# A change to a kernel

A Trainium2 kernel in Tile for eight cores. Each change is traced through the code before it is run; then its result is given, and at the end why.

## The inputs

From the reference program:

~~~python
kernel_name = 'mk_adaln_d1_jaxref_r8_2682d9'
_drawn_inputs = setup_float32
def setup_float32(seed: int=0):
    np.random.seed(seed)
    _w = jnp.asarray
    def _L0_attn_setup():
        import jax, jax.numpy as jnp
        import numpy as np
        DIM_IN, DIM_K, DIM_V, NH = (128, 128, 128, 16)
        DK, DV = (DIM_K // NH, DIM_V // NH)
        key = jax.random.key(0)
        kx, kq, kk, kv = jax.random.split(key, 4)
        x = jax.random.normal(kx, (4, 256, DIM_IN), dtype=jnp.float32)
        Wq = jax.random.normal(kq, (DIM_K, DIM_IN), dtype=jnp.float32) / np.sqrt(DIM_IN)
        Wk = jax.random.normal(kk, (DK, DIM_IN), dtype=jnp.float32) / np.sqrt(DIM_IN)
        Wv = jax.random.normal(kv, (DV, DIM_IN), dtype=jnp.float32) / np.sqrt(DIM_IN)
        return {'x': x, 'Wq': Wq, 'Wk': Wk, 'Wv': Wv}
    _L0_attn_in = _L0_attn_setup()
    def _L0_ffn_setup():
        import jax, jax.numpy as jnp
        import numpy as np
        TOP_K = 2
        key = jax.random.key(0)
        ks = jax.random.split(key, 6)
        B, T, H, E, F = (2, 256, 128, 8, 512)
        s = 0.02
        return {'hidden_states': jax.random.normal(ks[0], (B, T, H), dtype=jnp.float32), 'router_w': jax.random.normal(ks[1], (E, H), dtype=jnp.float32) * s, 'w1': jax.random.normal(ks[2], (E, F, H), dtype=jnp.float32) * s, 'b1': jax.random.normal(ks[3], (E, F), dtype=jnp.float32) * s, 'w2': jax.random.normal(ks[4], (E, H, F), dtype=jnp.float32) * s, 'b2': jax.random.normal(ks[5], (E, H), dtype=jnp.float32) * s}
    _L0_ffn_in = _L0_ffn_setup()
    _L0_c = _w((lambda *s: np.random.randn(*s).astype(np.float32) * 0.05)(8, 128))
    _L0_wmod = _w((lambda *s: np.random.randn(*s).astype(np.float32) * 0.05)(128, 6 * 128) * 128 ** (-0.5))
    _d = {'L0_attn_x': _L0_attn_in['x'], 'L0_attn_Wq': _L0_attn_in['Wq'], 'L0_attn_Wk': _L0_attn_in['Wk'], 'L0_attn_Wv': _L0_attn_in['Wv'], 'L0_ffn_router_w': _L0_ffn_in['router_w'], 'L0_ffn_w1': _L0_ffn_in['w1'], 'L0_ffn_b1': _L0_ffn_in['b1'], 'L0_ffn_w2': _L0_ffn_in['w2'], 'L0_ffn_b2': _L0_ffn_in['b2'], 'L0_c': _L0_c, 'L0_wmod': _L0_wmod}
    _x0 = _d['L0_attn_x']
    _d['L0_attn_x'] = jax.random.normal(jax.random.fold_in(jax.random.key(0), 1), (8, 512, 128), dtype=_x0.dtype)
    del _x0
    return _d
def setup_float32(seed=0):
    import zlib
    import numpy as np
    out = dict(_drawn_inputs(seed))
    spreads = {}
    factors = {'L0_ffn_router_w': 6.366,
     'L0_ffn_w1': 6.052,
     'L0_ffn_b1': 8.0,
     'L0_ffn_w2': 5.951,
     'L0_ffn_b2': 8.0}
    for name, (base, spread) in spreads.items():
        noise = np.random.default_rng([zlib.crc32(name.encode()), seed]).standard_normal(out[name].shape)
        drawn = base * np.exp(spread * noise) if base else spread * noise
        out[name] = jnp.asarray(drawn.astype(out[name].dtype))
    for name, factor in factors.items():
        out[name] = (out[name] * factor).astype(out[name].dtype)
    return out
def setup_inputs():
    return {k: jnp.asarray(v).astype(jnp.bfloat16) for k, v in setup_float32(0).items()}
~~~

## The kernel

This version passes the check below.

~~~python
import dataclasses
from contextlib import ExitStack, nullcontext
from concourse import mybir
import concourse.bass as bass
from concourse.masks import make_identity
from concourse.replica_groups import get_cc_xor_peer_info
AF = mybir.ActivationFunctionType
ALU = mybir.AluOpType
BF = mybir.dt.bfloat16
F32 = mybir.dt.float32
I32 = mybir.dt.int32
U32 = mybir.dt.uint32
SCALE = 8.0 ** -0.5
EPS = 1e-5
BOUND = 70.0
def input_shard_spec():
    cores = ("core_a", "core_b", "hbm")
    return {"L0_attn_x": (cores, None, None), "L0_c": (cores, None)}
def kernel(tc, ins, outs):
    nc = tc.nc
    out = outs[0]
    with (
        tc.tile_pool(name="const", bufs=1) as cp,
        tc.tile_pool(name="work", bufs=1) as wp,
        tc.tile_pool(name="pp", bufs=6) as pp,
        tc.tile_pool(name="dp", bufs=1, space=bass.MemoryType.DRAM) as dp,
        tc.tile_pool(name="ps_av", bufs=1, space=bass.MemoryType.PSUM) as ps_av,
        tc.tile_pool(name="ps_mm", bufs=1, space=bass.MemoryType.PSUM) as ps_mm,
    ):
        def mm_tile():
            return ps_mm.tile([128, 512], F32, name="mm")
        def av_tile():
            return ps_av.tile([128, 512], F32, name="av")
        sc_stack = ExitStack()
        ps_sc = sc_stack.enter_context(tc.tile_pool(name="ps_sc", bufs=3, space=bass.MemoryType.PSUM))
        def sc_tile():
            return ps_sc.tile([128, 1024], F32, name="sc")
        def body(stack):
            nc.scalar.preload_act_table_set("natural_log_exp_and_others")
            xt = cp.tile([128, 4, 128], BF, name="xt")
            x_d = ins["L0_attn_x"][0]
            nc.sync.dma_start(out=xt[:, 0:2, :], in_=x_d[0:256, :].rearrange("(p t) d -> p t d", t=2))
            c_col = cp.tile([128, 1], BF, name="c_col")
            nc.sync.dma_start(out=c_col[:], in_=ins["L0_c"][0:1, :].rearrange("o p -> p o"))
            wmod = cp.tile([128, 768], BF, name="wmod")
            nc.sync.dma_start(out=wmod[:], in_=ins["L0_wmod"][:, :])
            nc.sync.dma_start(out=xt[:, 2:4, :], in_=x_d[256:512, :].rearrange("(t p) d -> p t d", t=2))
            wk = cp.tile([8, 128], BF, name="wk")
            nc.sync.dma_start(out=wk[:], in_=ins["L0_attn_Wk"][:, :])
            wq = cp.tile([128, 128], BF, name="wq")
            nc.sync.dma_start(out=wq[:], in_=ins["L0_attn_Wq"][:, :])
            wv = cp.tile([8, 128], BF, name="wv")
            nc.sync.dma_start(out=wv[:], in_=ins["L0_attn_Wv"][:, :])
            rw = cp.tile([8, 128], BF, name="rw")
            nc.sync.dma_start(out=rw[:], in_=ins["L0_ffn_router_w"][:, :])
            b2n = cp.tile([8, 128], BF, name="b2n")
            nc.sync.dma_start(out=b2n[:], in_=ins["L0_ffn_b2"][:, :])
            w1t0 = cp.tile([128, 8, 512], BF, name="w1t0")
            w2t0 = cp.tile([128, 4, 8, 128], BF, name="w2t0")
            b1z = cp.tile([128, 8, 512], BF, name="b1z")
            ident = cp.tile([128, 128], BF, name="ident")
            make_identity(nc, ident[:])
            wqT = cp.tile([128, 152], BF, name="wqT")
            nc.gpsimd.memset(wqT[:, 128:152], 0.0)
            wkT = cp.tile([128, 128], BF, name="wkT")
            nc.gpsimd.memset(wkT[:], 0.0)
            vz = cp.tile([128, 4, 48], BF, name="vz")
            nc.gpsimd.memset(vz[:], 0.0)
            nc.gpsimd.memset(vz[:, :, 24:25], 1.0)
            epsc = cp.tile([128, 1], F32, name="epsc")
            nc.gpsimd.memset(epsc[:], EPS)
            identf = cp.tile([128, 128], F32, name="identf")
            nc.gpsimd.tensor_copy(identf[:], ident[:])
            mhalf = cp.tile([128, 2], F32, name="mhalf")
            nc.gpsimd.memset(mhalf[:], -0.5)
            iot = cp.tile([128, 8], F32, name="iot")
            nc.gpsimd.iota(iot[:], pattern=[[1, 8]], base=0, channel_multiplier=0, allow_small_or_imprecise_dtypes=True)
            pidx = cp.tile([128, 1], I32, name="pidx")
            nc.gpsimd.iota(pidx[:], pattern=[[1, 1]], base=0, channel_multiplier=1)
            econ = cp.tile([128, 128], F32, name="econ")
            nc.gpsimd.affine_select(econ[:], identf[:], pattern=[[0, 128]], compare_op=ALU.not_equal, fill=-1.0, base=-127, channel_multiplier=1)
            nc.gpsimd.memset(econ[:, 127:128], 0.0)
            onesf = cp.tile([128, 128], F32, name="onesf")
            nc.gpsimd.memset(onesf[:], 1.0)
            xn2f = [wp.tile([128, 2, 128], F32, name=f"xn2f{h}") for h in range(2)]
            wb = [wp.tile([128, 2, 128], BF, name=f"wb{h}") for h in range(2)]
            for h in range(2):
                nc.gpsimd.memset(xn2f[h][:, :, 127:128], 1.0)
                nc.gpsimd.memset(wb[h][:], 0.0)
            ones16 = cp.tile([128, 32], BF, name="ones16")
            nc.gpsimd.memset(ones16[:], 1.0)
            nc.gpsimd.affine_select(ones16[:, 0:16], ones16[:, 0:16], pattern=[[-8, 16]], compare_op=ALU.is_ge, fill=0.0, base=0, channel_multiplier=1)
            nc.gpsimd.affine_select(ones16[:, 0:16], ones16[:, 0:16], pattern=[[8, 16]], compare_op=ALU.is_ge, fill=0.0, base=7, channel_multiplier=-1)
            b2r = cp.tile([128, 128], BF, name="b2r")
            nc.gpsimd.memset(b2r[:], 0.0)
            nc.gpsimd.memset(b1z[:].rearrange("p e f -> p (e f)").bitcast(F32), 0.0)
            w1r = ins["L0_ffn_w1"].rearrange("e f z -> (e f) z")
            w1o = w1t0[:].rearrange("p e f -> p (e f)").unsqueeze(1)
            for i in range(2):
                nc.sync.dma_start_transpose(out=w1o[:, :, 2048 * i:2048 * i + 2048], in_=w1r[2048 * i:2048 * i + 2048, :])
            w2r = ins["L0_ffn_w2"].rearrange("e h f -> (e h) f")
            w2o = w2t0[:].rearrange("p t e h -> p t (e h)")
            for i in range(2):
                nc.sync.dma_start_transpose(out=w2o[:, :, 512 * i:512 * i + 512], in_=w2r[512 * i:512 * i + 512, :])
            nc.sync.dma_start(out=b1z[127:128, :, :], in_=ins["L0_ffn_b1"].rearrange("(o e) f -> o e f", o=1))
            wg16 = cp.tile([128, 2, 128], BF, name="wg16")
            for a in range(2):
                base = wmod[:, 256 + 16 * a:256 + 16 * a + 128]
                nc.gpsimd.tensor_copy(
                    wg16[:, a, :].rearrange("p (g h d) -> p g h d", g=4, h=2),
                    dataclasses.replace(base, ap=[base.ap[0], [32, 4], [8, 2], [1, 16]]))
            mv = wp.tile([128, 4, 2], F32, name="mv1")
            rs1 = wp.tile([128, 4], F32, name="rs1")
            lnv = wp.tile([128, 4], F32, name="lnv")
            xn = wp.tile([128, 4, 128], BF, name="xn")
            hT = wp.tile([128, 512], BF, name="hT")
            kT = wp.tile([128, 512], BF, name="kT")
            qall = wp.tile([128, 4, 512], BF, name="qall")
            qT = [qall[:, j, :] for j in range(4)]
            def stats(t):
                st = wp.tile([128, 6], F32, name=f"st1{t}")
                nc.vector.bn_stats(st[:], xt[:, t, :])
                return st
            def rstd(a):
                s = slice(2 * a, 2 * a + 2)
                nc.scalar.activation(lnv[:, s], mv[:, s, 1], AF.Ln, bias=epsc[:])
                nc.scalar.activation(rs1[:, s], lnv[:, s], AF.Exp, scale=-0.5)
            def norm(t):
                nc.vector.tensor_scalar(xn[:, t, :], xt[:, t, :], mv[:, t, 0:1], rs1[:, t:t + 1], op0=ALU.subtract, op1=ALU.mult)
            def spin(o, n):
                nc.tensor.matmul(o[:, 0:n], lhsT=warm[:, 0:128], rhs=warm[:, 0:n], start=True, stop=True)
            def proj(o, w, half):
                nc.tensor.matmul(o, lhsT=w, rhs=hT[:, 256 * half:256 * half + 256], start=True, stop=True)
            def wqv(j):
                return wqT[:, 8 * j:8 * j + 128]
            with tc.manual_schedule(engines={mybir.EngineType.DVE}):
                warm = cp.tile([128, 512], BF, name="warm")
                nc.vector.memset(warm[:], 0.0)
                pj = sc_tile()
                for i in range(14):
                    spin(pj[:], 256)
                st = [stats(t) for t in range(2)]
                nc_ = wp.tile([128, 1], F32, name="nc_")
                nc.vector.tensor_scalar(nc_[:], c_col[:], -1.0, 80.0, op0=ALU.mult, op1=ALU.min)
                for t in range(2):
                    nc.vector.bn_aggr(mv[:, t, :], st[t][:])
                ec = wp.tile([128, 1], F32, name="ec")
                nc.scalar.activation(ec[:], nc_[:], AF.Exp)
                rstd(0)
                ec1 = wp.tile([128, 1], F32, name="ec1")
                nc.vector.tensor_scalar(ec1[:], ec[:], 1.0, None, op0=ALU.add)
                rc = wp.tile([128, 1], F32, name="rc")
                nc.vector.reciprocal(rc[:], ec1[:])
                sc = wp.tile([128, 1], BF, name="sc")
                nc.vector.tensor_tensor(sc[:], rc[:], c_col[:], op=ALU.mult)
                for t in range(2):
                    norm(t)
                pm, pw = mm_tile(), av_tile()
                pwb = pw[:].bitcast(BF)
                for i in range(2):
                    nc.tensor.matmul(pm[:, i:i + 1], lhsT=wmod[:, 128 * i:128 * i + 128], rhs=sc[:], start=True, stop=True)
                sa = cp.tile([128, 1], F32, name="sa")
                ca1 = cp.tile([128, 1], F32, name="ca1")
                nc.vector.tensor_scalar(ca1[:], pm[:, 1:2], 1.0, None, op0=ALU.add)
                nc.vector.tensor_copy(sa[:], pm[:, 0:1])
                pt = [sc_tile(), sc_tile()]
                def xpose(a):
                    ptb = pt[a][:].bitcast(BF)
                    for k in range(2):
                        nc.tensor.transpose(ptb[:, 128 * k:128 * k + 128], xn[:, 2 * a + k, :], ident[:])
                def modul(a):
                    ptb = pt[a][:].bitcast(BF)
                    nc.vector.tensor_scalar(hT[:, 256 * a:256 * a + 256], ptb[:, 0:256], ca1[:], sa[:], op0=ALU.mult, op1=ALU.add)
                spin(pt[0][:], 256)
                xpose(0)
                nc.tensor.transpose(pwb[:, 128:136], wk[:], ident[0:8, 0:8])
                nc.tensor.transpose(pwb[:, 0:128], wq[:], ident[:])
                nc.scalar.copy(
                    wkT[:].rearrange("p (g d) -> p g d", g=4)[:, :, 0:8],
                    pwb[:, 128:136].unsqueeze(1).to_broadcast([128, 4, 8]),
                )
                nc.scalar.copy(wqT[:, 0:128], pwb[:, 0:128])
                st = [stats(t) for t in (2, 3)]
                modul(0)
                for t in range(2):
                    nc.vector.bn_aggr(mv[:, 2 + t, :], st[t][:])
                rstd(1)
                pk, pq = mm_tile(), av_tile()
                for i in range(2):
                    spin(pt[1][:], 256)
                proj(pk[:, 0:256], wkT[:], 0)
                proj(pq[:, 0:256], wqv(0), 0)
                for i in range(4):
                    spin(pt[1][:], 256)
                nc.vector.tensor_copy(kT[:, 0:256], pk[:, 0:256])
                nc.scalar.copy(qT[0][:, 0:256], pq[:, 0:256])
                for t in range(2):
                    norm(2 + t)
            pexp = {}
            def scores_mm(u, tl):
                half, j, ktp = u // 8, (u % 8) // 2, u % 2
                return [
                    lambda k=k, g=g: nc.tensor.matmul(
                        tl[g // 2][:, 512 * (g % 2) + 256 * k:512 * (g % 2) + 256 * k + 256],
                        lhsT=kT[32 * g:32 * g + 32, 128 * (2 * ktp + k):128 * (2 * ktp + k) + 128],
                        rhs=qT[j][32 * g:32 * g + 32, 256 * half:256 * half + 256],
                        start=True, stop=True)
                    for k in range(2) for g in range(4)]
            def scores(u):
                tl = [sc_tile(), sc_tile()]
                for f in scores_mm(u, tl):
                    f()
                pexp[u] = [pp.tile([128, 1024], BF, name="p") for _ in range(2)]
                for gp in range(2):
                    nc.scalar.activation(pexp[u][gp][:], tl[gp][:], AF.Exp, scale=SCALE)
            def av_mm(u, pav, ps):
                j, ktp = (u % 8) // 2, u % 2
                a, hh = divmod(j, 2)
                return [
                    lambda kt=kt, g=g: nc.tensor.matmul(
                        pav[32 * g:32 * g + 32, 256 * a:256 * a + 256],
                        lhsT=vz[:, kt, 16 - 16 * hh:48 - 16 * hh],
                        rhs=ps[g // 2][:, 512 * (g % 2) + 256 * (kt % 2):512 * (g % 2) + 256 * (kt % 2) + 256],
                        start=(hh == 0 and kt == 0), stop=(hh == 1 and kt == 3),
                        skip_group_check=True,
                        tile_position=(0, 32 * g))
                    for kt in (2 * ktp, 2 * ktp + 1) for g in range(4)]
            def av(u, pav):
                for f in av_mm(u, pav, pexp.pop(u)):
                    f()
            sqs = [wp.tile([128, 512], BF, name=f"sq{i}") for i in range(2)]
            nmx = wp.tile([128, 2], F32, name="nmx")
            def t_square():
                for i, t in enumerate((qT[0], kT[:])):
                    nc.gpsimd.tensor_tensor(sqs[i][:], t, t, op=ALU.mult)
            def t_norms(o):
                for t in range(4):
                    for i in range(2):
                        nc.tensor.matmul(o[:, 32 * t + 16 * i:32 * t + 16 * i + 16], lhsT=sqs[i][:, 128 * t:128 * t + 128], rhs=ones16[:, 16 * i:16 * i + 16], start=True, stop=True)
            def t_norms_max(o):
                v = o.rearrange("p (t i h) -> p i t h", t=4, i=2)
                for i in range(2):
                    nc.vector.tensor_reduce(nmx[:, i:i + 1], v[:, i, :, :], axis=mybir.AxisListType.XY, op=ALU.max)
            def t_flag():
                p = mm_tile()
                spin(p, 512)
                for i in range(2):
                    nc.tensor.matmul(p[0:1, 128 * i:128 * i + 128], lhsT=nmx[:, i:i + 1], rhs=identf[:], start=True, stop=True)
                top = wp.tile([1, 2], F32, name="top")
                nc.vector.tensor_reduce(top[:].unsqueeze(2), p[0:1, 0:256].rearrange("p (i t) -> p i t", i=2), axis=mybir.AxisListType.X, op=ALU.max)
                qk = wp.tile([1, 1], F32, name="qk")
                nc.vector.tensor_tensor(qk[:], top[:, 0:1], top[:, 1:2], op=ALU.mult)
                unsafe = wp.tile([1, 1], I32, name="unsafe")
                nc.vector.tensor_scalar(unsafe[:], qk[:], 4.0 * (BOUND / SCALE) ** 2, 0.0, op0=ALU.is_le, op1=ALU.is_equal)
                return unsafe
            def t_load(unsafe):
                engs = [mybir.EngineType.PE, mybir.EngineType.Activation, mybir.EngineType.DVE]
                flag = nc.values_load(unsafe[0:1, 0:1], engines=engs, min_val=0, max_val=1, skip_runtime_bounds_check_because="it is the result of a comparison")
                return flag
            sT, sV, sA = [tc.alloc_semaphore(n) for n in ("guard_pe", "guard_dve", "guard_act")]
            low = cp.tile([128, 1], F32, name="low")
            one8 = cp.tile([128, 1], F32, name="one8")
            nm = cp.tile([128, 128], BF, name="nm")
            nc.gpsimd.memset(nm[:], 0.0)
            tmod = cp.tile([128, 1], I32, name="tmod")
            nc.gpsimd.iota(tmod[:], pattern=[[1, 1]], base=0, channel_multiplier=1)
            def t_masks():
                nc.vector.tensor_scalar(tmod[:], pidx[:], 31, None, op0=ALU.bitwise_and)
                nc.vector.tensor_scalar(low[:], tmod[:], 8, None, op0=ALU.is_lt)
                nc.vector.tensor_scalar(one8[:], tmod[:], 8, None, op0=ALU.is_equal)
            def guard(flag, pav):
                with tc.If(flag > 0):
                    tl, mt = [sc_tile(), sc_tile()], mm_tile()
                    pt = [pp.tile([128, 1024], BF, name="p") for _ in range(2)]
                    rm = wp.tile([128, 4], F32, name="rm")
                    kz = wp.tile([128, 4, 512], BF, name="kz")
                    vw = wp.tile([128, 4, 240], BF, name="vw")
                    ptb = mt[:].bitcast(BF)[:, 0:128]
                    qf_ = qall[:].rearrange("p j q -> p (j q)")
                    vwf = vw[:].rearrange("p k d -> p (k d)")
                    kzf = kz[:].rearrange("p g k -> p (g k)")
                    rows = [slice(32 * g, 32 * g + 32) for g in range(4)]
                    with tc.tile_critical(sync_engine=mybir.EngineType.DVE):
                        te, ve, ae = nc.tensor, nc.vector, nc.scalar
                        with te.Fori(0, 16) as n:
                            te.wait_ge(sV, n * 4 + 8)
                            for g in range(4):
                                te.matmul(tl[g // 2][:, 512 * (g % 2):512 * (g % 2) + 512], lhsT=qf_[:, bass.ds(n * 128, 128)], rhs=kz[:, g, :], start=True, stop=True).then_inc(sT, 1)
                            te.wait_ge(sV, n * 4 + 11)
                            te.transpose(ptb, nm[:], ident[:]).then_inc(sT, 1)
                        te.wait_ge(sV, 77)
                        def score(kcol, qcol):
                            for k in range(2):
                                for g in range(4):
                                    o = 512 * (g % 2) + 256 * k
                                    te.matmul(tl[g // 2][:, o:o + 256], lhsT=kzf[:, bass.ds(kcol + (128 * k + 512 * g), 128)], rhs=qf_[:, bass.ds(qcol, 256)], start=True, stop=True).then_inc(sT, 1)
                        with te.Fori(0, 2) as a, te.Fori(0, 2) as hh, te.Fori(0, 2) as ktp:
                            done = a * 8 + hh * 4 + ktp * 2
                            te.wait_ge(sA, done)
                            score(ktp * 256, a * 1024 + hh * 512)
                            te.wait_ge(sA, done + 2)
                            for k in range(2):
                                for g in range(4):
                                    o = 512 * (g % 2) + 256 * k
                                    te.matmul(pav[:, bass.ds(a * 256, 256)], lhsT=vwf[:, bass.ds(ktp * 480 + (240 * k + 112 - 32 * g) - hh * 16, 128)], rhs=pt[g // 2][:, o:o + 256], start=False, stop=False, skip_group_check=True).then_inc(sT, 1)
                        for i in range(2):
                            te.wait_ge(sA, 16 + 2 * i)
                            score(256 * i, 256)
                        def spread():
                            for g in range(4):
                                ve.tensor_copy(kz[rows[g], g, :], kT[rows[g], :]).then_inc(sV, 1)
                        ve.memset(kz[:], 0.0).then_inc(sV, 1)
                        ve.memset(vw[:], 0.0).then_inc(sV, 1)
                        ve.memset(pav[:, 0:512], 0.0).then_inc(sV, 1)
                        ve.wait_ge(sV, 3)
                        spread()
                        ve.tensor_copy(vw[:, :, 112:121], vz[:, :, 16:25]).then_inc(sV, 1)
                        with ve.Fori(0, 16) as n:
                            ve.wait_ge(sT, n * 5 + 4)
                            for i in range(2):
                                ve.tensor_reduce(rm[:, 2 * i:2 * i + 2], tl[i][:].rearrange("p (a b) -> p a b", a=2), axis=mybir.AxisListType.X, op=ALU.max).then_inc(sV, 1)
                            ve.wait_ge(sV, n * 4 + 10)
                            ve.tensor_scalar(nm[:].rearrange("p (g d) -> p g d", g=4)[:, :, 8:9], rm[:].unsqueeze(2), -1.0, None, op0=ALU.mult).then_inc(sV, 1)
                            ve.wait_ge(sT, n * 5 + 5)
                            q_ = qf_[:, bass.ds(n * 128, 128)]
                            ve.scalar_tensor_tensor(q_, q_, low[:], ptb, op0=ALU.mult, op1=ALU.add).then_inc(sV, 1)
                        ve.wait_ge(sV, 72)
                        ve.tensor_scalar(kT[:], kT[:], one8[:], None, op0=ALU.add).then_inc(sV, 1)
                        ve.wait_ge(sV, 73)
                        spread()
                        with ae.Fori(0, 8) as i:
                            ae.wait_ge(sT, i * 16 + 88)
                            for gp in range(2):
                                ae.activation(pt[gp][:], tl[gp][:], AF.Exp, scale=SCALE).then_inc(sA, 1)
                        for i in range(2):
                            ae.wait_ge(sT, 80 + 128 + 8 * i + 8)
                            for gp in range(2):
                                ae.activation(pexp[8 + i][gp][:], tl[gp][:], AF.Exp, scale=SCALE).then_inc(sA, 1)
            gate16 = cp.tile([128, 2], F32, name="gate16")
            gbc = cp.tile([128, 1], F32, name="gbc")
            cb1 = cp.tile([128, 1], F32, name="cb1")
            sb_ = cp.tile([128, 1], F32, name="sb_")
            qb = cp.tile([128, 128], BF, name="qb")
            qf = cp.tile([128, 128], F32, name="qf")
            dgb = cp.tile([128, 128], F32, name="dgb")
            gbB = cp.tile([128, 128], F32, name="gbB")
            rwT = cp.tile([128, 8], F32, name="rwT")
            rwQ = cp.tile([128, 8], F32, name="rwQ")
            w1T = cp.tile([128, 8, 512], BF, name="w1T")
            w2T = cp.tile([128, 8, 4, 128], BF, name="w2T")
            def t_k1q1():
                p = mm_tile()
                proj(p[:, 0:256], wkT[:], 1)
                pw2 = av_tile()
                nc.tensor.transpose(pw2[:].bitcast(BF)[:, 0:8], wv[:], ident[0:8, 0:8])
                proj(pw2[:, 256:512], wqv(1), 0)
                nc.vector.tensor_copy(kT[:, 256:512], p[:, 0:256])
                nc.vector.tensor_copy(wvT[:], pw2[:].bitcast(BF)[:, 0:8])
                nc.vector.tensor_copy(qT[1][:, 0:256], pw2[:, 256:512])
            wvT = cp.tile([128, 8], BF, name="wvT")
            def t_vq2():
                p = mm_tile()
                spin(p, 256)
                spin(p, 256)
                for kt in range(4):
                    nc.tensor.matmul(p[:, 8 * kt:8 * kt + 8], lhsT=hT[:, 128 * kt:128 * kt + 128], rhs=wvT[:], start=True, stop=True)
                proj(p[:, 256:512], wqv(2), 0)
                nc.vector.tensor_copy(vz[:, :, 16:24], p[:, 0:32].rearrange("p (k d) -> p k d", k=4))
                nc.vector.tensor_copy(qT[2][:, 0:256], p[:, 256:512])
            def t_q3mod():
                p = mm_tile()
                spin(p, 512)
                spin(p, 256)
                proj(p[:, 0:256], wqv(3), 0)
                pb = p[:].bitcast(BF)
                nc.tensor.transpose(pb[:, 512:520], rw[:], ident[0:8, 0:8])
                for a in range(2):
                    nc.tensor.matmul(p[:, 384 + a:385 + a], lhsT=wg16[:, a, :], rhs=sc[:], start=True, stop=True)
                for o, i in ((2, 5), (3, 3), (4, 4)):
                    nc.tensor.matmul(p[:, 384 + o:385 + o], lhsT=wmod[:, 128 * i:128 * i + 128], rhs=sc[:], start=True, stop=True)
                nc.vector.tensor_copy(qT[3][:, 0:256], p[:, 0:256])
                nc.vector.tensor_copy(rwT[:], pb[:, 512:520])
                p = p[:, 384:389]
                md = wp.tile([128, 5], F32, name="md")
                nc.vector.tensor_copy(md[:], p[:, 0:5])
                nc.vector.tensor_scalar(cb1[:], md[:, 4:5], 1.0, None, op0=ALU.add)
                g3 = md[:, 0:3]
                sgn = wp.tile([128, 3], F32, name="sgn")
                nc.vector.tensor_scalar(sgn[:], g3, 0.0, 2.0, op0=ALU.is_ge, op1=ALU.mult)
                ngm = wp.tile([128, 3], F32, name="ngm")
                nc.vector.tensor_scalar(ngm[:], g3, -1.0, 0.25, op0=ALU.mult, op1=ALU.max)
                mag = wp.tile([128, 3], F32, name="mag")
                nc.vector.tensor_tensor(mag[:], g3, ngm[:], op=ALU.max)
                gt = wp.tile([128, 3], F32, name="gt")
                nc.vector.scalar_tensor_tensor(gt[:], sgn[:], -1.0, mag[:], op0=ALU.add, op1=ALU.mult)
                pm8 = wp.tile([128, 1], I32, name="pm8")
                nc.vector.tensor_scalar(pm8[:], pidx[:], 8, None, op0=ALU.bitwise_and)
                msk = wp.tile([128, 1], F32, name="msk")
                nc.vector.tensor_scalar(msk[:], pm8[:], 0, None, op0=ALU.is_equal)
                gm = wp.tile([128, 2], F32, name="gm")
                nc.vector.tensor_scalar(gm[:], gt[:, 0:2], 1.0, msk[:], op0=ALU.subtract, op1=ALU.mult)
                nc.vector.tensor_scalar(gate16[:], gm[:], 1.0, None, op0=ALU.add)
                nc.vector.tensor_copy(gbc[:], gt[:, 2:3])
                nc.vector.tensor_copy(sb_[:], md[:, 3:4])
                nc.vector.tensor_scalar(qf[:], econ[:], cb1[:], None, op0=ALU.mult)
                nc.vector.tensor_copy(qf[:, 127:128], sb_[:])
                nc.vector.tensor_copy(qb[:], qf[:])
                nc.vector.tensor_scalar(dgb[:], identf[:], gbc[:], None, op0=ALU.mult)
            def t_q4(j):
                p = mm_tile()
                spin(p, 512)
                proj(p[:, 0:256], wqv(j), 1)
                proj(p[:, 256:512], wqv(j + 1), 1)
                nc.vector.tensor_copy(qT[j][:, 256:512], p[:, 0:256])
                nc.vector.tensor_copy(qT[j + 1][:, 256:512], p[:, 256:512])
            def t_gbrw():
                p = mm_tile()
                spin(p, 256)
                nc.tensor.matmul(p[:, 0:128], lhsT=onesf[:], rhs=dgb[:], start=True, stop=True)
                nc.tensor.matmul(p[:, 128:136], lhsT=qf[:], rhs=rwT[:], start=True, stop=True)
                t_norms(p[:, 256:384])
                nc.vector.tensor_copy(gbB[:], p[:, 0:128])
                nc.vector.tensor_copy(rwQ[:], p[:, 128:136])
                t_norms_max(p[:, 256:384])
                nc.vector.tensor_tensor(b2r[0:8, :], b2n[:], gbB[0:8, :], op=ALU.mult)
            def t_w2(e):
                nc.gpsimd.tensor_tensor(
                    w2T[:, e, :, :], w2t0[:, :, e, :],
                    gbB[:].unsqueeze(1).to_broadcast([128, 4, 128]), op=ALU.mult)
            def t_w1(e, p=None, c0=0, c1=512, o=0):
                if p is None:
                    p = mm_tile()[:]
                    spin(p, 512)
                nc.tensor.matmul(p[:, o:o + c1 - c0], lhsT=qb[:], rhs=w1t0[:, e, c0:c1], start=True, stop=True)
                return lambda: nc.vector.tensor_tensor(w1T[:, e, c0:c1], p[:, o:o + c1 - c0], b1z[:, e, c0:c1], op=ALU.add)
            accS = [wp.tile([128, 2, 256], BF, name=f"accS{h}") for h in range(2)]
            x1 = [wp.tile([128, 2, 128], F32, name=f"x1{h}") for h in range(2)]
            xTb = [wp.tile([128, 256], BF, name=f"xTb{h}") for h in range(2)]
            xTf = [wp.tile([128, 256], F32, name=f"xTf{h}") for h in range(2)]
            acc = [wp.tile([128, 2, 128], F32, name=f"acc{h}") for h in range(2)]
            wts = [wp.tile([128, 2, 8], F32, name=f"wts{h}") for h in range(2)]
            def post_evac(h, pav, a):
                nc.vector.tensor_scalar(accS[h][:, a, :], pav[:, 256 * a:256 * a + 256], gate16[:, a:a + 1], None, op0=ALU.mult)
            def post1(h, pt):
                pb = pt.bitcast(BF)[:, 0:512]
                pv = pb.rearrange("p (t g a q) -> p t g a q", t=2, g=4, a=2)
                for t in range(2):
                    for a in range(2):
                        nc.tensor.transpose(pv[:, t, :, a, :], accS[h][:, a, 128 * t:128 * t + 128], ident[:])
                ph = pb.rearrange("p (s q) -> p s q", q=16)
                rec = wp.tile([128, 32], F32, name=f"rec{h}")
                nc.vector.reciprocal(rec[:].unsqueeze(2), ph[:, :, 8:9])
                at = wp.tile([128, 32, 8], F32, name=f"at{h}")
                nc.vector.tensor_tensor(at[:], ph[:, :, 0:8], rec[:].unsqueeze(2).to_broadcast([128, 32, 8]), op=ALU.mult)
                nc.vector.tensor_tensor(
                    x1[h][:].rearrange("p a b -> p (a b)"), at[:].rearrange("p a b -> p (a b)"),
                    xt[:, 2 * h:2 * h + 2, :].rearrange("p a b -> p (a b)"), op=ALU.add)
                mv2 = wp.tile([128, 2, 2], F32, name=f"mv2{h}")
                for t in range(2):
                    st = wp.tile([128, 6], F32, name=f"st2{h}{t}")
                    nc.vector.bn_stats(st[:], x1[h][:, t, :])
                    nc.vector.bn_aggr(mv2[:, t, :], st[:])
                ve = wp.tile([128, 2], F32, name=f"ve{h}")
                nc.vector.tensor_scalar(ve[:], mv2[:, :, 1], EPS, None, op0=ALU.add)
                rs = wp.tile([128, 2], F32, name=f"rs2{h}")
                nc.gpsimd.tensor_tensor(rs[:], ve[:], mhalf[:], op=ALU.pow)
                for t in range(2):
                    nc.vector.tensor_scalar(xn2f[h][:, t, 0:127], x1[h][:, t, 0:127], mv2[:, t, 0:1], rs[:, t:t + 1], op0=ALU.subtract, op1=ALU.mult)
            def post2(h, pt):
                for t in range(2):
                    nc.tensor.transpose(pt[:, 128 * t:128 * t + 128], xn2f[h][:, t, :], identf[:])
                nc.vector.tensor_copy(xTb[h][:], pt[:, 0:256])
                nc.vector.tensor_copy(xTf[h][:], pt[:, 0:256])
            def post3(h, pt, use_exp):
                for t in range(2):
                    nc.tensor.matmul(pt[:, 8 * t:8 * t + 8], lhsT=xTf[h][:, 128 * t:128 * t + 128], rhs=rwQ[:], start=True, stop=True)
                lg = pt[:, 0:16].rearrange("p (a b) -> p a b", a=2)
                mx = wp.tile([128, 2, 8], F32, name=f"mx{h}")
                ix = wp.tile([128, 2, 8], U32, name=f"ix{h}")
                for t in range(2):
                    nc.vector.max_with_indices(mx[:, t, :], ix[:, t, :], lg[:, t, :])
                df = wp.tile([128, 2], F32, name=f"df{h}")
                nc.vector.tensor_tensor(df[:].unsqueeze(2), mx[:, :, 1:2], mx[:, :, 0:1], op=ALU.subtract)
                ixf = wp.tile([128, 2, 8], F32, name=f"ixf{h}")
                nc.vector.tensor_copy(ixf[:].rearrange("p a b -> p (a b)"), ix[:].rearrange("p a b -> p (a b)"))
                w01 = wp.tile([128, 2, 2], F32, name=f"w01{h}")
                tw = wp.tile([128, 2], F32, name=f"tw{h}")
                if use_exp:
                    nc.scalar.activation(tw[:], df[:], AF.Exp)
                    e1 = wp.tile([128, 2], F32, name=f"e1{h}")
                    nc.vector.tensor_scalar(e1[:], tw[:], 1.0, None, op0=ALU.add)
                    nc.vector.reciprocal(w01[:, :, 0], e1[:])
                    nc.vector.tensor_tensor(w01[:, :, 1], w01[:, :, 0], tw[:], op=ALU.mult)
                else:
                    nc.scalar.activation(tw[:], df[:], AF.Tanh, scale=0.5)
                    nc.vector.tensor_scalar(w01[:, :, 0], tw[:], -0.5, 0.5, op0=ALU.mult, op1=ALU.add)
                    nc.vector.tensor_scalar(w01[:, :, 1], tw[:], 0.5, 0.5, op0=ALU.mult, op1=ALU.add)
                ws = []
                for k in range(2):
                    eq = wp.tile([128, 2, 8], F32, name=f"eq{h}_{k}")
                    nc.vector.tensor_tensor(
                        eq[:], iot[:].unsqueeze(1).to_broadcast([128, 2, 8]),
                        ixf[:, :, k:k + 1].to_broadcast([128, 2, 8]), op=ALU.is_equal)
                    wk = wp.tile([128, 2, 8], F32, name=f"wk{h}_{k}")
                    nc.vector.tensor_tensor(wk[:], eq[:], w01[:, :, k:k + 1].to_broadcast([128, 2, 8]), op=ALU.mult)
                    ws.append(wk)
                nc.vector.tensor_tensor(wts[h][:], ws[0][:], ws[1][:], op=ALU.add)
                nc.vector.tensor_copy(wb[h][:, :, 0:8], wts[h][:])
            wbT = [wp.tile([128, 256], BF, name=f"wbT{h}") for h in range(2)]
            def post4(h, pt):
                ptb = pt.bitcast(BF)
                for t in range(2):
                    nc.tensor.transpose(ptb[:, 128 * t:128 * t + 128], wb[h][:, t, :], ident[:])
                nc.vector.tensor_copy(wbT[h][:], ptb[:, 0:256])
            def post5(h, pt):
                for t in range(2):
                    nc.tensor.matmul(pt[:, 128 * t:128 * t + 128], lhsT=wbT[h][:, 128 * t:128 * t + 128], rhs=b2r[:], start=True, stop=True)
                if h == 0:
                    nc.vector.tensor_tensor(acc[h][:].rearrange("p a b -> p (a b)"), pt[:, 0:256], x1[h][:].rearrange("p a b -> p (a b)"), op=ALU.add)
                else:
                    nc.vector.tensor_tensor(acc[h][:, 0, :], pt[:, 0:128], acc[h][:, 0, :], op=ALU.add)
                    nc.vector.tensor_tensor(acc[h][:, 1, :], pt[:, 128:256], x1[h][:, 1, :], op=ALU.add)
            pavs = {}
            def spun(n):
                p = mm_tile()
                for i in range(n):
                    spin(p, 512)
                return p[:]
            def do_w1(e):
                t_w1(e)()
            def with_w1(n, e, half, f):
                p = spun(n)
                ev = t_w1(e, p, 256 * half, 256 * half + 256, 256)
                f(p)
                ev()
            misc = {
                1: [t_q3mod],
                2: [lambda: t_q4(0), t_square],
                3: [lambda: t_q4(2)],
                4: [t_gbrw, t_masks],
                5: [lambda: open_cc(), lambda: flags.append(t_flag())],
                6: [lambda: flags.append(t_load(flags.pop())), lambda: do_w1(0)],
                7: [lambda: do_w1(1)],
                8: [lambda: guard(flags[0], pavs[0]), lambda: post_evac(0, pavs[0], 0), lambda: post_evac(0, pavs[0], 1), lambda: do_w1(2)],
                9: [lambda: with_w1(1, 3, 0, lambda p: post1(0, p))],
                10: [lambda: do_w1(4)],
                11: [lambda: do_w1(5)],
                12: [lambda: with_w1(1, 3, 1, lambda p: post2(0, p))],
                13: [lambda: with_w1(1, 7, 0, lambda p: post3(0, p, True))],
                14: [lambda: do_w1(6)],
                15: [lambda: with_w1(1, 7, 1, lambda p: post4(0, p))],
            }
            for e in range(8):
                misc[5 + e].append(lambda e=e: t_w2(e))
            parts = [(0, 2), (2, 3), (3, 4)]
            ev = [cp.tile([128, 8, 256], BF, name="ev0")]
            ev += [dp.tile([8, 128, 128], BF, name=f"ev{k}") for k in (1, 2)]
            nc.gpsimd.memset(ev[0][:].rearrange("p a b -> p (a b)").bitcast(F32), 0.0)
            for k in (1, 2):
                nc.sync.dma_start(out=ev[k][:].flatten().rearrange("(p x) -> p x", p=128), in_=ev[0][:].rearrange("p a b -> p (a b)")[:, 0:1024])
            ccs = []
            def open_cc():
                ccs.append(stack.enter_context(tc.collective(replica_groups=[list(range(8))], shared_outs=[e_[:] for e_ in ev], sems=3)))
            def deliver(i):
                cc = ccs[0]
                lo, hi = parts[i]
                for arm in tc.SwitchCoreId([mybir.EngineType.Pool], n=128):
                    r = arm.logical % 8
                    base = arm.logical - r
                    if r == 0:
                        if i == 0:
                            cc.wait_entry_barrier(synchronizes=[e_[:] for e_ in ev])
                        tot = 0
                        for s in range(1, 8):
                            tot += bin(get_cc_xor_peer_info(base + s, s).peer_dma_mask).count("1")
                        cc.wait_inc(cc.sems[i], tot, acquire=[ev[i][:]])
                    else:
                        peer = get_cc_xor_peer_info(arm.logical, r)
                        cc.remote_dma(
                            ev[0][:, r, :] if i == 0 else ev[i][r, :, :], outb[:, lo:hi, :].rearrange("p a b -> p (a b)"),
                            remote_sem=cc.sems[i], pid=peer.peer_pid, routing_id=peer.peer_routing_id, dma_engine_mask=peer.peer_dma_mask)
                if i == 0:
                    o = out[:, 0:256, :].rearrange("r (p t) d -> p r (t d)", t=2)
                    nc.sync.dma_start(out=o[:, 0, :], in_=outb[:, 0:2, :].rearrange("p t d -> p (t d)"))
                    nc.sync.dma_start(out=o[:, 1:8, :], in_=ev[0][:, 1:8, :])
                else:
                    rows = slice(128 + 128 * i, 256 + 128 * i)
                    nc.sync.dma_start(out=out[0, rows, :], in_=outb[:, lo, :])
                    nc.sync.dma_start(out=out[1:8, rows, :], in_=ev[i][1:8, :, :])
            flags = []
            scores(0)
            xpose(1)
            modul(1)
            t_k1q1()
            for u in range(16):
                if u + 1 < 16:
                    scores(u + 1)
                if u == 0:
                    t_vq2()
                if u >= 1:
                    h = (u - 1) // 8
                    if h not in pavs:
                        pavs[h] = av_tile()[:]
                    av(u - 1, pavs[h])
                with tc.manual_schedule(engines={mybir.EngineType.DVE}) if 5 <= u <= 8 else nullcontext():
                    for f in misc.get(u, []):
                        f()
            nc.scalar.preload_act_table_set("gelu_and_others")
            sc_stack.close()
            ps_h = stack.enter_context(tc.tile_pool(name="ps_h", bufs=6, space=bass.MemoryType.PSUM, reuse_waits="tile"))
            def h_tile():
                return ps_h.tile([128, 512], F32, name="h")
            outb = cp.tile([128, 4, 128], BF, name="outb")
            aseq = [(0, 0, 2, e, 2 * k, 2) for e in range(8) for k in range(2)]
            aseq += [(1, t, t + 1, e, 0, 4) for t in range(2) for e in range(8)]
            bseq = [(0, 0, 2, e) for e in range(8)] + [(1, t, t + 1, e) for t in range(2) for e in range(8)]
            ges = {}
            nb = [0]
            def moe_a(h, lo, hi, e, f0, nf):
                n = 128 * (hi - lo)
                ph = h_tile()
                for k in range(nf):
                    ft = f0 + k
                    nc.tensor.matmul(ph[:, n * k:n * k + n], lhsT=w1T[:, e, 128 * ft:128 * ft + 128], rhs=xTb[h][:, 128 * lo:128 * hi], start=True, stop=True)
                g_ = pp.tile([128, 512], BF, name="g", bufs=8)
                nc.scalar.activation(g_[:], ph[:], AF.Gelu)
                for k in range(nf):
                    for t in range(lo, hi):
                        ges[(h, t, e, f0 + k)] = g_[:, n * k + 128 * (t - lo):n * k + 128 * (t - lo) + 128]
            def moe_b(h, lo, hi, e):
                po = ((mm_tile, av_tile, h_tile)[nb[0] % (2 if h == 0 else 3)]())[:]
                nb[0] += 1
                for t in range(lo, hi):
                    for ft in range(4):
                        nc.tensor.matmul(po[:, 128 * t:128 * t + 128], lhsT=ges.pop((h, t, e, ft)), rhs=w2T[:, e, ft, :], start=(ft == 0), stop=(ft == 3))
                for t in range(lo, hi):
                    dst = outb[:, 2 * h + t, :] if e == 7 else acc[h][:, t, :]
                    src = x1 if (h, t, e) == (1, 0, 0) else acc
                    nc.vector.scalar_tensor_tensor(dst, po[:, 128 * t:128 * t + 128], wts[h][:, t, e:e + 1], src[h][:, t, :], op0=ALU.mult, op1=ALU.add)
            ai = [0]
            def upto(n):
                while ai[0] <= n and ai[0] < len(aseq):
                    moe_a(*aseq[ai[0]])
                    ai[0] += 1
            av(15, pavs[1])
            post_evac(1, pavs[1], 0)
            post_evac(1, pavs[1], 1)
            upto(2)
            post5(0, h_tile()[:])
            upto(3)
            post1(1, h_tile()[:])
            upto(4)
            before = {
                4: [lambda: post2(1, h_tile()[:])],
                5: [lambda: post3(1, h_tile()[:], False)],
                9: [lambda: post4(1, h_tile()[:])],
                11: [lambda: post5(1, h_tile()[:])],
            }
            for i, bs in enumerate(bseq):
                upto(2 * i + 4 if i < 8 else i + 10)
                for f in before.get(i, []):
                    f()
                moe_b(*bs)
                if i in (7, 15, 23):
                    deliver((i - 7) // 8)
        with ExitStack() as stack, tc.manual_schedule(engines={mybir.EngineType.PE, mybir.EngineType.Activation, mybir.EngineType.Pool}):
            body(stack)
~~~

## The check

Each version is built for the chip and then run in the instruction-level simulator with its race detector on. The run must end, and the outputs must be finite and agree with the reference within bounds. A version can fail by a data race, a semaphore race, a deadlock, NaN or inf, wrong values, a read of memory that it has not written, or a refusal by the build. The simulator fills memory that was never written with NaN and refuses most reads of bytes that still belong to an earlier tile. Tile gives a tile its slot at its first write; tiles of one tag take their slots in the order in which the code first writes them, while other ready work may be reordered; a deadlock over slots is found when the kernel is built. The race detector takes semaphore waits and drains, with what follows from them, as order. Queue order serves between TensorE's matmuls and transposes, except in the row-tile case below; on another engine it does not order a compute instruction's write after an earlier compute instruction's read, whatever the distance. It also counts as data races, when nothing orders them, two engines on one PSUM bank and 32-partition quadrant, reads included; two matmuls from different row tiles of one tiling mode into one bank and quadrant; and two Pool instructions in which different Q7 cores both read or both write the same 16 partitions, the cores being counted from each operand's start partition. A wait on an engine's compute instruction covers its earlier compute instructions. Most reads of SBUF or PSUM bytes last written under another tensor's name are refused, padding included.

## Change 1, to the kernel above

~~~diff
--- before.py
+++ after.py
@@ -206,8 +206,9 @@
                         rhs=qT[j][32 * g:32 * g + 32, 256 * half:256 * half + 256],
                         start=True, stop=True)
                     for k in range(2) for g in range(4)]
+            sct = []
             def scores(u):
-                tl = [sc_tile(), sc_tile()]
+                tl = sct[:] = [sc_tile(), sc_tile()]
                 for f in scores_mm(u, tl):
                     f()
                 pexp[u] = [pp.tile([128, 1024], BF, name="p") for _ in range(2)]
@@ -270,7 +271,7 @@
                 nc.vector.tensor_scalar(one8[:], tmod[:], 8, None, op0=ALU.is_equal)
             def guard(flag, pav):
                 with tc.If(flag > 0):
-                    tl, mt = [sc_tile(), sc_tile()], mm_tile()
+                    tl, mt = sct, mm_tile()
                     pt = [pp.tile([128, 1024], BF, name="p") for _ in range(2)]
                     rm = wp.tile([128, 4], F32, name="rm")
                     kz = wp.tile([128, 4, 512], BF, name="kz")
@@ -471,7 +472,8 @@
                     nc.tensor.transpose(pt[:, 128 * t:128 * t + 128], xn2f[h][:, t, :], identf[:])
                 nc.vector.tensor_copy(xTb[h][:], pt[:, 0:256])
                 nc.vector.tensor_copy(xTf[h][:], pt[:, 0:256])
-            def post3(h, pt, use_exp):
+            mid = {}
+            def post3(h, pt):
                 for t in range(2):
                     nc.tensor.matmul(pt[:, 8 * t:8 * t + 8], lhsT=xTf[h][:, 128 * t:128 * t + 128], rhs=rwQ[:], start=True, stop=True)
                 lg = pt[:, 0:16].rearrange("p (a b) -> p a b", a=2)
@@ -483,6 +485,9 @@
                 nc.vector.tensor_tensor(df[:].unsqueeze(2), mx[:, :, 1:2], mx[:, :, 0:1], op=ALU.subtract)
                 ixf = wp.tile([128, 2, 8], F32, name=f"ixf{h}")
                 nc.vector.tensor_copy(ixf[:].rearrange("p a b -> p (a b)"), ix[:].rearrange("p a b -> p (a b)"))
+                mid[h] = df, ixf
+            def post3w(h, use_exp):
+                df, ixf = mid[h]
                 w01 = wp.tile([128, 2, 2], F32, name=f"w01{h}")
                 tw = wp.tile([128, 2], F32, name=f"tw{h}")
                 if use_exp:
@@ -515,11 +520,9 @@
             def post5(h, pt):
                 for t in range(2):
                     nc.tensor.matmul(pt[:, 128 * t:128 * t + 128], lhsT=wbT[h][:, 128 * t:128 * t + 128], rhs=b2r[:], start=True, stop=True)
-                if h == 0:
-                    nc.vector.tensor_tensor(acc[h][:].rearrange("p a b -> p (a b)"), pt[:, 0:256], x1[h][:].rearrange("p a b -> p (a b)"), op=ALU.add)
-                else:
-                    nc.vector.tensor_tensor(acc[h][:, 0, :], pt[:, 0:128], acc[h][:, 0, :], op=ALU.add)
-                    nc.vector.tensor_tensor(acc[h][:, 1, :], pt[:, 128:256], x1[h][:, 1, :], op=ALU.add)
+                for t in range(2):
+                    src = x1 if (h, t) == (1, 1) else acc
+                    nc.vector.tensor_tensor(acc[h][:, t, :], pt[:, 128 * t:128 * t + 128], src[h][:, t, :], op=ALU.add)
             pavs = {}
             def spun(n):
                 p = mm_tile()
@@ -546,9 +549,9 @@
                 10: [lambda: do_w1(4)],
                 11: [lambda: do_w1(5)],
                 12: [lambda: with_w1(1, 3, 1, lambda p: post2(0, p))],
-                13: [lambda: with_w1(1, 7, 0, lambda p: post3(0, p, True))],
-                14: [lambda: do_w1(6)],
-                15: [lambda: with_w1(1, 7, 1, lambda p: post4(0, p))],
+                13: [lambda: with_w1(1, 7, 0, lambda p: post3(0, p))],
+                14: [lambda: post3w(0, True), lambda: do_w1(6)],
+                15: [lambda: with_w1(1, 7, 1, lambda p: None)],
             }
             for e in range(8):
                 misc[5 + e].append(lambda e=e: t_w2(e))
@@ -635,7 +638,7 @@
                         nc.tensor.matmul(po[:, 128 * t:128 * t + 128], lhsT=ges.pop((h, t, e, ft)), rhs=w2T[:, e, ft, :], start=(ft == 0), stop=(ft == 3))
                 for t in range(lo, hi):
                     dst = outb[:, 2 * h + t, :] if e == 7 else acc[h][:, t, :]
-                    src = x1 if (h, t, e) == (1, 0, 0) else acc
+                    src = x1 if e == 0 and (h, t) != (1, 1) else acc
                     nc.vector.scalar_tensor_tensor(dst, po[:, 128 * t:128 * t + 128], wts[h][:, t, e:e + 1], src[h][:, t, :], op0=ALU.mult, op1=ALU.add)
             ai = [0]
             def upto(n):
@@ -646,13 +649,15 @@
             post_evac(1, pavs[1], 0)
             post_evac(1, pavs[1], 1)
             upto(2)
-            post5(0, h_tile()[:])
+            post4(0, h_tile()[:])
             upto(3)
             post1(1, h_tile()[:])
             upto(4)
             before = {
+                2: [lambda: post5(0, h_tile()[:])],
                 4: [lambda: post2(1, h_tile()[:])],
-                5: [lambda: post3(1, h_tile()[:], False)],
+                5: [lambda: post3(1, h_tile()[:])],
+                6: [lambda: post3w(1, False)],
                 9: [lambda: post4(1, h_tile()[:])],
                 11: [lambda: post5(1, h_tile()[:])],
             }
~~~

### Trace

**Step 1. Hunks in order.**
- `scores`: `tl = sct[:] = [sc_tile(), sc_tile()]` keeps the latest two tiles of tag `sc` (3 slots of 2 banks).
- `guard`: `tl` becomes `sct` instead of two new `sc` tiles; `mt`, `pt`, `rm`, `kz`, `vw` stay.
- `post3` is cut after `ixf`; `mid[h]` carries `df, ixf`; `post3w(h, use_exp)` holds the rest.
- `post5` is rewritten: per `t`, adds PSUM to `acc`, or to `x1` for `(1, 1)`.
- `misc` 13, 14, 15: `post3(0)` at 13, `post3w(0, True)` at 14, no `post4(0)` at 15.
- `moe_b`: for `e == 0` the source is `x1`, except `(1, 1)`.
- Tail: `post4(0)` takes the place of `post5(0)`; `post5(0)` moves before `moe_b` 2; `post3w(1, False)` before 6. Tag `h` (6 slots) gets one more tile.

**Step 2. Which tiles are in `sct` at the guard?** At u = 8 the loop runs `scores(u + 1)`, so `scores(9)`, then `av(7, pavs[0])`, then `misc[8]`, whose first entry is `guard`. Thus `sct` holds the two tiles of unit 9. The chained assignment gives `tl` the list itself and copies its items into `sct`; `scores_mm` uses that private list. `tl = sct` in the guard is an alias that `scores(10)` later changes, but every use in the guard, the `Fori` bodies included, is traced inside the call, before u = 9. No wrong tile is reached.

**Step 3. Does the guard destroy scores still needed?** Unit 9's scores are read by two `AF.Exp` activations into `pexp[9]`, traced right after the matmuls. Those reads stand before the guard in program order, and Activation is scheduled manually. The guard overwrites `tl` and ends with `for i in range(2)` writing `pexp[8 + i]`, so units 8 and 9 are recomputed anyway. Unit 10 is scored after the guard with the altered `qall` and `kT`. Values survive in both branches.

**Step 4. Order around the shared tiles.** Could the guard's PE write of `tl` overtake the Exp of unit 9? Tile tracks read-after-write and write-after-read for each tile, and the critical section accesses `tl` by name, as it accesses `pexp[8]`, `pexp[9]`, `pav`, `qall` and `kT`, all first written outside the `If`. Inside, the first tl matmul waits `sV >= 8`: 3 memsets, 4 copies of `spread`, 1 `vw` copy, total 8. The counters are untouched: 8 + 16·4 = 72, then 73, then 77; sT after 16 trips is 80, matching `i * 16 + 88`. No increment depended on the old tiles.

For the branch not taken: `scores(10)` needs two slots, one free and one held by unit 9. The release of a tile depends on all its accessors, the earlier Exp as well as the guard, so skipping the guard does not drop the Exp from the order. How the builder lowers that release across the `If` is not printed; `nm` and `pav` have the same mixed use.

**Step 5. Slots of `sc`.** Unit 9 holds 2 of 3; unit 10 takes the third and one freed after the guard. The guard itself asks for no slot now, so nothing it waits for stands behind it. In the old text it asked for two more. Pressure falls; no cycle.

**Step 6. The split of `post3`.** `post3` writes `mx`, `ix`, `df`, `ixf`; `post3w` reads only `df`, `ixf`, `iot`, `wts[h]`, and its own `w01`, `tw`, `e1`, `eq`, `wk`. No read of `lg` or `pt` remains in it. `mid[0]` is set at u = 13, read at 14; `mid[1]` at i = 5, read at 6. Each of these names is allocated once per `h`, so no slot is reused between. The Exp at u = 14 follows the exps of `scores(15)` and precedes the switch to `gelu_and_others`; the Tanh at i = 6 comes after it, as the old Tanh at i = 5 did. On Activation the Tanh stands behind gelu A16; it needs `post3(1)`, whose PE matmuls came at i = 5. PE order therefore never waits on something later.

**Step 7. u = 15 without `post4`.** `with_w1(1, 7, 1, lambda p: None)` still writes `p[:, 256:512]` and `ev()` reads it into `w1T[:, 7, 256:512]`. Halves 0 and 1 of expert 7 are both produced. The columns 0:256 hold only spin output that nobody reads.

**Step 8. `post4(0)` in a tile `h`.** It transposes `wb[0]`, memset whole and given columns 0:8 by `post3w(0)`. The transposes write bf16 columns 0:256 of the bitcast tile, unit step, even runs, and VectorE copies them to `wbT[0]`. `wbT[0]` is then read only by `post5(0)` at i = 2. Written before read, in the right name.

**Step 9. The accumulators, by hand.**
- h = 0, i = 0 (e = 0): `src = x1`, so `acc[0][t] = w·po + x1` for t = 0, 1. i = 1: source `acc`. Before i = 2: `post5(0)` adds the bias to `acc`. i = 2..6 go on from `acc`; i = 7 writes `outb`.
- h = 1, t = 0: i = 8, e = 0, source `x1`, writes `acc[1][0]`. i = 9, 10 use it. Before 11, `post5(1)` adds into `acc[1][0]` and sets `acc[1][1] = pt + x1`. i = 15 writes `outb`.
- h = 1, t = 1: i = 16, e = 0 is the exception `(1, 1)`, source `acc`, which was set at 11.

Would any residual or bias be missed, or counted twice? Each token half gets `x1` once and `post5` once. No `acc` slice is read before its first write. Only the order of fp32 additions changes for h = 0.

**Step 10. Slots of `h`, `g`, `mm`, `av`.** Order: A0, A1, A2, post4(0), A3, post1(1), A4; i = 1: A5, A6; i = 2: A7, A8, then post5(0); i = 3: A9, A10. Six slots: A5 takes A0's slot after its gelu, A6 takes A1's, A7 takes A2's, A8 takes post4's slot after its copy, and the post5 tile takes A3's. The post5 reads need `acc[0]` from `moe_b` 0 and 1, whose PE work stands earlier and sits in `mm` and `av`. At i below 8, `g` holds 2i + 5 made less 2i freed, 5 of 8. The DVE consumers of post1(1) depend on `accS[1]`, evacuated before. No holder waits for a later tile.

**Step 11. Operands.** `post5` takes one PSUM and one SBUF input of [128, 128] fp32 on VectorE; the Trainium skill on PSUM allows one tensor input from PSUM. All operands start at partition 0. Each `h` tile is one bank, apart from `mm` and `av`, so no new pair of engines shares a bank unordered.

**Step 12. Weighing.** No fault found. The riskiest access is the guard's write to the tiles of `scores(9)` inside the `If`; the activation into `pexp[9]` before it and Tile's tracking by tile close it, with the recomputation of `pexp[8 + i]`. What remains is the unseen handling of tiles that cross the `If`. The forecast is a pass.

Verdict before the run: it passes the check (chance of passing: 88 in 100).

### Result

The version passed the check.

## Why change 1 passed

A near version read memory that it had not written, or went out of bounds:

~~~text
concourse.bass_interp.WorkerFailure: Worker process crashed during simulation: 1 (exit code 1), 2 (exit code 1), 3 (exit code 1), 4 (exit code 1), 5 (exit code 1), 6 (exit code 1), 7 (exit code 1), 8 (exit code 1)
Worker 1 raised RuntimeError: Attempt to read data for sbuf tensor acc1_307 (id: 83) accessed memory that's partially uninitialized
(The other workers' errors are in this exception's `raised`, and on stderr.)
~~~

From that version to this one:

~~~diff
--- before.py
+++ after.py
@@ -521,6 +521,7 @@
                 for t in range(2):
                     nc.tensor.matmul(pt[:, 128 * t:128 * t + 128], lhsT=wbT[h][:, 128 * t:128 * t + 128], rhs=b2r[:], start=True, stop=True)
-                a_ = acc[h][:].rearrange("p a b -> p (a b)")
-                nc.vector.tensor_tensor(a_, pt[:, 0:256], a_, op=ALU.add)
+                for t in range(2):
+                    src = x1 if (h, t) == (1, 1) else acc
+                    nc.vector.tensor_tensor(acc[h][:, t, :], pt[:, 128 * t:128 * t + 128], src[h][:, t, :], op=ALU.add)
             pavs = {}
             def spun(n):
@@ -638,5 +639,5 @@
                 for t in range(lo, hi):
                     dst = outb[:, 2 * h + t, :] if e == 7 else acc[h][:, t, :]
-                    src = x1 if e == 0 else acc
+                    src = x1 if e == 0 and (h, t) != (1, 1) else acc
                     nc.vector.scalar_tensor_tensor(dst, po[:, 128 * t:128 * t + 128], wts[h][:, t, e:e + 1], src[h][:, t, :], op0=ALU.mult, op1=ALU.add)
             ai = [0]
~~~

The risk lay in `acc[1]`. `post5(1)` is called before i = 11 of `bseq`, when only token half t = 0 of h = 1 has been through `moe_b` (i = 8, 9 and 10). Half t = 1 reaches `moe_b` first at i = 16.

The near version made one add over the whole tile, `tensor_tensor(a_, pt[:, 0:256], a_, op=ALU.add)`. At i = 11 its second half had no writer yet, which is what the message reports: `acc1_307` "partially uninitialized". The message names the tensor and no instruction. The near version's other accumulator sites, `moe_b` with `x1` at e = 0, read `acc[1]` only after a write, so that add is the pinned reader.

Here the add is split by `t`, and `src = x1 if (h, t) == (1, 1) else acc` makes the first write to `acc[1][1]` from `x1` plus bias. The matching `e == 0 and (h, t) != (1, 1)` makes i = 16 read `acc`, so the bias is kept and the residual counted once. `acc[0]` is written whole at i = 0, before `post5(0)` at i = 2.

The rule, no read of unwritten memory, is the checker's, seen in the message. In the earlier passing kernel `post5` took `x1` for the same half.

On a chip. No chip run of this version is shown, and a pass in the simulator leaves that open.

The trace in hindsight. The forecast was right, and step 9 decided it: it ran both halves of h = 1 and found `acc[1][1]` "set at 11" from `x1`.

Step 10 has a false count: "A5 takes A0's slot after its gelu". A0, A1, A2, post4(0), A3 and post1(1) already fill six slots, so if slots passed on in rotation A4 would take A0's. A5 would then take A1's, A6 A2's, A7 post4's, A8 A3's, and the `post5` tile would take post1's, not "A3's". The conclusion stands, since post1's readers need nothing later.

Step 4 left the release of the shared `sc` tiles across the `If` open; the pass settles that the program builds. Whether the taken branch ran is not shown.

To carry over. When a step that adds into an accumulator is moved or merged, list for each slice of it which writer comes first at that loop index, and make that writer alone take the seed instead of the accumulator.
